# A change to a kernel

A Trainium2 kernel in raw Bass. Each change is traced through the code before it is run; then its result is given, and at the end why.

## The inputs

From the reference program:

~~~python
kernel_name = 'mk_xattn_ffn_d1_seqx_r2_65e051'
~~~

The reference program's inputs, by name, type and shape:

~~~text
x: float32 [32, 256, 512]
ctx_1024: float32 [32, 256, 512]
L0_xattn_Wt: float32 [256, 256]
L0_xattn_Wp: float32 [256, 256]
L0_xattn_Wg: float32 [256, 256]
L0_xattn_Wz: float32 [8, 32, 32]
L0_xattn_gamma: float32 [256]
L0_xattn_beta: float32 [256]
L0_ffn_w_gate: float32 [1408, 512]
L0_ffn_w_up: float32 [1408, 512]
L0_ffn_w_down: float32 [512, 1408]
~~~

## The kernel

This version passes the check below. Parts that the changes do not touch are left out, as marked.

~~~python
from contextlib import ExitStack
import concourse.bass as bass
from concourse import mybir
P = 128
F32 = mybir.dt.float32
F16 = mybir.dt.float16
BF16 = mybir.dt.bfloat16
F32R = mybir.dt.float32r
U32 = mybir.dt.uint32
ALU = mybir.AluOpType
ACT = mybir.ActivationFunctionType
AX_X = mybir.AxisListType.X
BLK = 16
# ... lines 14 to 24 left out
def at_least(eng, sem, n):
    if isinstance(n, int) and n <= 0:
        return
    eng.wait_ge(sem, n)
# ... lines 29 to 31 left out
def build(nc, x, ctx_in, Wt, Wp, Wg, Wz, gamma, beta, w_gate, w_up, w_down, out):
    NB, C, D = x.shape
    H = w_gate.shape[0]
    G = Wz.shape[0]
    CG = C // G
    HT = C // P
    NT = NB * HT
    KD = D // P
    KH = H // P
    GROUPS = 3
# ... lines 42 to 46 left out
    WCOLS = KD * H
# ... lines 48 to 50 left out
    with ExitStack() as stack:
        def sb(name, shape, dt=F32):
            return stack.enter_context(nc.sbuf_tensor(name, shape, dt))
        def psum(name, shape, dt=F32):
            return stack.enter_context(nc.psum_tensor(name, shape, dt))
        def sem(name):
            return stack.enter_context(nc.semaphore(name))
        pairs = psum("pairs", [P, 2, 2, 512])
        work = psum("work", [P, 3, 512])
        tbank = work[:, 0:2].rearrange("p a (k n) -> p a k n", n=P)
        obank = work[:, 2]
        last_bank = [pairs[:, r // 2, r % 2, :] for r in range(GROUPS)]
        w_sum = work[:].rearrange("p a n -> p (a n)")[:, 0:H]
        ubank = psum("ubank", [P, D])
# ... lines 65 to 70 stand in the diff
        floor_col = sb("floor_col", [P, 2])
        gb = sb("gb", [P, 2, HT])
        early = sb("early", [P, 2 * HT * C + HT * CG])
        w_nat = early[:, 0:2 * HT * C].rearrange("p (n h c) -> p n h c", n=2, h=HT)
        wz_nat = early[:, 2 * HT * C:2 * HT * C + HT * CG].rearrange("p (h c) -> p h c", h=HT)
        wz_bd = sb("wz_bd", [P, HT, P])
        wzT = sb("wzT", [P, HT, P])
        wp = sb("wp", [P, HT, C])
        wgT = sb("wgT", [P, HT, C])
        wuT = [sb(f"wuT_{part}", [P, HT, C], F32R) for part in ("hi", "lo")]
        w1 = [[sb(f"w_{n}_{part}", [P, KD, H], F16) for part in ("hi", "lo")] for n in ("gate", "up")]
        w2_parts = sb("w2_parts", [P, 2, KH, D], F16)
# ... lines 83 to 90 stand in the diff
        w_pow = sb("w_pow", [P, 3, 2])
        w_unit = sb("w_unit", [P, 3])
        w_gain = sb("w_gain", [P, 3])
        w_top = sb("w_top", [1, 3])
        ones_row = sb("ones_row", [1, P])
        x_in = sb("x_in", [P, HT, D])
        c_in = sb("c_in", [P, HT, D])
        xc = sb("xc", [P, HT, D])
        q_parts = sb("q_parts", [P, HT, 2, D], F16)
        c_parts = sb("c_parts", [P, HT, 2, D], F16)
        qT = sb("qT", [P, HT, 2, KD, P], F16)
        cT = sb("cT", [P, HT, 2, KD, P], F16)
        c_wide = [sb(f"c_{part}", [P, HT, D], F32R) for part in ("hi", "lo")]
        c_norm = sb("c_norm", [P, 4, HT])
        gram_sb = sb("gram_sb", [P, HT, C])
        ln1_st = sb("ln1_st", [P, HT, 6])
        ln1_mv = sb("ln1_mv", [P, HT, 2])
        ln1_rs = sb("ln1_rs", [P, HT, 2])
        u_sb = sb("u_sb", [P, HT, D])
        u_sum = sb("u_sum", [P, HT, 2])
# ... lines 111 to 116 stand in the diff
        v_sb = sb("v_sb", [P, D])
        x1 = sb("x1", [P, 4, D])
        xn = sb("xn", [P, D])
        xm = sb("xm", [P, D], BF16)
        xq = sb("xq", [P, D])
# ... lines 122 to 128 left out
        hq = sb("hq", [P, H])
# ... lines 130 to 137 left out
        hT = [hT_parts[:, part] for part in range(2)]
        hq_parts = raw[:, 1, 0:H].bitcast(F16).rearrange("p (a k) -> p a k", a=2)
        xq_parts = raw[:, 1, H:H + D].bitcast(F16).rearrange("p (a k) -> p a k", a=2)
# ... lines 141 to 146 stand in the diff
        diag_zeroed = sem("diag_zeroed")
        vectors_loaded = sem("vectors_loaded")
        attw_loaded = sem("attw_loaded")
# ... lines 150 to 173 left out
        w_rest_done = sem("w_rest_done")
# ... lines 175 to 192 left out
        c_fit_ready = sem("c_fit_ready")
        c_turned = sem("c_turned")
# ... lines 195 to 200 stand in the diff
        mixed_done = sem("mixed_done")
        u_done = sem("u_done")
        u_copied = sem("u_copied")
        pg_summed = sem("pg_summed")
# ... lines 205 to 207 left out
        grp_done = sem("grp_done")
        grp_copied = sem("grp_copied")
# ... lines 210 to 212 left out
        aff_steps = sem("aff_steps")
# ... lines 214 to 233 left out
        h_done = sem("h_done")
# ... lines 235 to 284 left out
        ALL_SETS = len(weight_sets)
# ... lines 286 to 290 left out
        def pair_of(j, s, c):
            return int(j * c == 2) if isinstance(j, int) and j < HT else (s + c) % 2
        def gram_bank(b):
# ... lines 294 to 299 stand in the diff
        @block.sync
        def _(sp):
            def load_x(b):
                at_least(sp, q_ready, HT * b)
                sp.dma_start(x_in[:], x_dram[b]).then_inc(x_loaded, 16)
            def load_ctx(b):
                at_least(sp, c_ready, HT * b)
                at_least(sp, xc_ready, HT * b)
                sp.dma_start(c_in[:], c_dram[b]).then_inc(c_loaded, 16)
            def load_raw(f):
                m, n = divmod(f, 2)
                dst = staged_half(f)
                if m == 2:
                    sp.dma_start(dst.rearrange("p (r k) -> p r k", k=H),
                                 raw_dram[m][:, 2 * n:2 * n + 2, :]).then_inc(raw_loaded[f], 16)
                else:
                    r, rest = divmod(HALF, D)
                    whole = dst[:, 0:r * D] if n == 0 else dst[:, rest:]
                    part = dst[:, r * D:] if n == 0 else dst[:, 0:rest]
# ... lines 319 to 324 stand in the diff
                sp.dma_start_transpose(qT[:].rearrange("p h a k n -> p (h a k) n"),
                                       q_parts[:].rearrange("p h a k -> p (h a k)")).then_inc(q_turned, 16)
            def turn_c(b):
                made = HT * b + HT if isinstance(b, int) else sp.to_reg(HT * b + HT)
                wait_apart(sp, minus_made, c_fit_ready, made)
                sp.dma_start_transpose(cT[:].rearrange("p h a k n -> p (h a k) n"),
                                       c_parts[:].rearrange("p h a k -> p (h a k)")).then_inc(c_turned, 16)
            def turn_x(t, s):
                made = t + 1 if isinstance(t, int) else sp.to_reg(t + 1)
                wait_apart(sp, minus_made, x_lo_done, made)
                sp.dma_start_transpose(xT_parts[s][:].rearrange("p a k n -> p (a k) n"),
                                       xq_parts.rearrange("p a k -> p (a k)")).then_inc(x_turned, 16)
            def turn_h(j):
                made = 2 * j + 2 if isinstance(j, int) else sp.to_reg(2 * j + 2)
                wait_apart(sp, minus_made, h_lo_done, made)
                sp.dma_start_transpose(hT_parts[:].rearrange("p a k n -> p (a k) n"),
                                       hq_parts.rearrange("p a k -> p (a k)")).then_inc(h_turned, 16)
            def store(j, s):
                sp.wait_ge(o_ready, j + 1)
                sp.dma_start(o_dram[j], o_sb[:, s, :]).then_inc(o_written[s], 16)
# ... lines 345 to 347 left out
            for dst, w in ((w_nat[:, 0], Wt), (wp[:], Wp), (w_nat[:, 1], Wg)):
                sp.dma_start(dst, w.rearrange("(h p) c -> p h c", p=P)).then_inc(attw_loaded, 16)
            sp.dma_start(wz_nat, Wz.rearrange("(h g) o c -> (g o) h c", h=HT)).then_inc(attw_loaded, 16)
            load_ctx(0)
            with nc.allow_non_contiguous_dma("512 numbers"):
                for n, w in enumerate((gamma, beta)):
                    sp.dma_start(gb[:, n, :], w.rearrange("(h p) -> p h", p=P)).then_inc(vectors_loaded, 16)
# ... lines 355 to 360 left out
            sp.wait_ge(w_rest_done, sets_of_half)
# ... lines 362 to 364 left out
            turn_q(1)
            load_x(2)
# ... lines 367 to 372 stand in the diff
            store(0, 0)
            def body(i):
                more = not isinstance(i, int) or i + 1 < NB
                ahead = not isinstance(i, int) or i + 2 < NB
                j = HT * i
                turn_h(j - 1)
                turn_x(j + 1, 1)
                if ahead:
                    turn_c(i + 2)
                store(j - 1, 1)
                turn_h(j)
                if ahead:
                    turn_q(i + 2)
# ... lines 386 to 392 stand in the diff
            turn_x(NT - 1, 1)
            store(NT - 3, 1)
# ... lines 395 to 397 left out
            for s in range(2):
                sp.wait_ge(o_written[s], 16 * (NT // 2))
        @block.tensor
        def _(pe):
            def gram(b):
# ... lines 403 to 408 stand in the diff
                        for part, qpart in PARTS:
                            mm = pe.matmul(dst[:, s * C:(s + 1) * C].rearrange("p (h n) -> p h n", n=P),
                                           cT[:, s, part, k, :], qT[:, :, qpart, k, :],
                                           start=(k == 0 and part == 0 and qpart == 0), stop=(k == KD - 1 and part == 1))
                mm.then_inc(gram_done, 1)
            def mixed(b):
                pe.wait_ge(gram_copied, HT * b + HT)
                at_least(pe, pg_summed, HT * b)
                dst = mixed_bank(b)
                for s in range(HT):
                    for k in range(HT):
                        mm = pe.matmul(dst[:, s * C:(s + 1) * C], wgT[:, k, s * P:(s + 1) * P], gram_sb[:, k, :],
                                       start=(k == 0), stop=(k == HT - 1))
                mm.then_inc(mixed_done, 1)
# ... lines 423 to 427 left out
            def u_second(b):
                pe.wait_ge(gram_copied, HT * b + HT)
            def u_part(b, s, k, wpart, part):
                mm = pe.matmul(u_bank(b, s), wuT[wpart][:, k, s * P:(s + 1) * P], c_wide[part][:, k, :],
                               start=(k == 0 and wpart == 0 and part == 0), stop=(k == HT - 1 and wpart == 1))
                if k == HT - 1 and wpart == 1:
                    mm.then_inc(u_done, 1)
            def u_rows(b, s):
                if s == 0:
                    u_first(b)
                else:
                    u_second(b)
# ... lines 440 to 454 stand in the diff
                a, b = SPANS[c]
                for k in range(KD):
                    for part, wpart in PARTS:
                        for n in range(2):
                            mm = pe.matmul(pairs[:, pair, n, 0:b - a], xT[s][part][:, k, :],
                                           w1[n][wpart][:, k, a:b],
                                           start=(k == 0 and part == 0 and wpart == 0), stop=(k == KD - 1 and part == 1))
                mm.then_inc(gu_done, 1)
            def hidden_and_u(j, s, c, b):
                pair = pair_of(j, s, c)
                first, last = SPANS[c]
                u_first(b)
                for k in range(KD):
                    if k == KD // 2:
                        u_second(b)
                    for part, wpart in PARTS:
                        for n in range(2):
                            mm = pe.matmul(pairs[:, pair, n, 0:last - first], xT[s][part][:, k, :],
                                           w1[n][wpart][:, k, first:last],
                                           start=(k == 0 and part == 0 and wpart == 0), stop=(k == KD - 1 and part == 1))
                        if k == KD - 1 and part == 1:
                            mm.then_inc(gu_done, 1)
                        u_part(b, k // HT, k % HT, part, wpart)
            def output(j):
                at_least(pe, o_ready, j)
                pe.wait_ge(h_turned, 16 * j + 16)
                for k in range(KH):
                    for part, wpart in PARTS:
                        mm = pe.matmul(obank[:, :], hT[part][:, k, :], w2[wpart][:, k, :],
                                       start=(k == 0 and part == 0 and wpart == 0), stop=(k == KH - 1 and part == 1))
                mm.then_inc(o_done, 1)
            def turn_last(r):
# ... lines 487 to 489 left out
                for k in range(a // P, b // P):
                    mm = pe.transpose(last_bank[r][:, k * P - a:(k + 1) * P - a], hq[:, k * P:(k + 1) * P], ident[:, :])
# ... lines 492 to 498 left out
            def output_lo(r):
                a, b = SPANS[r]
                pe.wait_ge(h_lo_done, 2 * LAST + r + 1)
                for k in range(a // P, b // P):
                    mm = pe.matmul(pairs[:, 1, 1, :], hT[1][:, k, :], w2[0][:, k, :], start=False, stop=(k == KH - 1))
                if r == GROUPS - 1:
                    mm.then_inc(o_done, 1)
            def turn_weights(k):
# ... lines 507 to 509 left out
                for c, col in enumerate(cols):
                    mm = pe.transpose(pairs[:, 1, k % 2, c * P:(c + 1) * P], staged(m, col, P), ident[:, :])
                mm.then_inc(w_turned, 1)
            def turn_again(k):
# ... lines 514 to 518 left out
                pe.matmul(pairs[:, 1, k % 2, 0:len(cols) * P].rearrange("p (c n) -> p c n", n=P), minus_ident[:, :], dst[0],
                          start=False, stop=True).then_inc(w_rest_done, 1)
# ... lines 521 to 531 left out
            pe.wait_ge(ident_made, 2)
            pe.wait_ge(attw_loaded, 64)
            for k in range(HT):
                for s in range(HT):
                    mm = pe.transpose(tbank[:, 0, k * HT + s, :], w_nat[:, 1, s, k * P:(k + 1) * P], ident[:, :])
            mm.then_inc(attw_in_psum, 1)
            pe.wait_ge(diag_made, P // CG)
            for s in range(HT):
                mm = pe.transpose(obank[:, s * P:(s + 1) * P], wz_bd[:, s, :], ident[:, :])
            mm.then_inc(attw_in_psum, 1)
            pe.wait_ge(attw_copied, 2)
            for k in range(HT):
                for s in range(HT):
# ... lines 545 to 553 stand in the diff
            pe.wait_ge(consts_made, 1)
            pe.wait_ge(minus_made, 1)
            unit_read(0)
# ... lines 557 to 559 left out
            mixed(0)
# ... lines 561 to 648 left out
            pe.wait_ge(pg_summed, 4)
# ... lines 650 to 656 left out
            pe.wait_ge(h_done, 4)
            hidden(1, 1, 1)
            pe.wait_ge(w_lo_done, ALL_SETS)
            hidden(1, 1, 2)
            output(0)
            def body(i):
                more = not isinstance(i, int) or i + 1 < NB
                j = HT * i
                if more:
# ... lines 666 to 685 stand in the diff
                pe.wait_ge(h_done, GROUPS * (j + 1))
                hidden(j + 1, 1, 1)
# ... lines 688 to 694 stand in the diff
            pe.wait_ge(h_done, GROUPS * (NT - 3) + 2)
            hidden(NT - 2, 0, 0)
            pe.wait_ge(h_done, GROUPS * (NT - 2))
            hidden(NT - 2, 0, 1)
            pe.wait_ge(h_done, GROUPS * (NT - 2) + 1)
            hidden(NT - 2, 0, 2)
            output(NT - 3)
            pe.wait_ge(x_turned, 16 * (NT - 1) + 16)
            pe.wait_ge(h_done, GROUPS * (NT - 2) + 2)
            hidden(NT - 1, 1, 0)
            pe.wait_ge(h_done, GROUPS * (NT - 1))
            hidden(NT - 1, 1, 1)
            pe.wait_ge(h_done, GROUPS * (NT - 1) + 1)
# ... lines 708 to 719 left out
        def _(act):
# ... lines 721 to 725 left out
                at_least(act, xc_ready, HT * b)
                nc.scalar.dma_start(c_in[:], c_dram[b]).then_inc(c_loaded, 16)
# ... lines 728 to 737 stand in the diff
                nc.scalar.activation(u_sb[:, s, :], u_bank(b, s), ACT.Identity,
                                     accum_out=u_sum[:, s, 0:1]).then_inc(u_copied, 1)
            def u_moments(b, s):
                at_least(act, grp_done, b)
                at_least(act, sq_steps, 2 * b)
                act.wait_ge(u_copied, HT * b + s + 1)
                nc.scalar.activation(rowst[:, s, 1:2], u_sum[:, s, 0:1], ACT.Identity, scale=-1.0 / D).then_inc(u_mean_made, 1)
                act.wait_ge(u_mean_made, HT * b + s + 1)
                nc.scalar.activation(u_bank(b, s), u_sb[:, s, :], ACT.Square, bias=rowst[:, s, 1:2],
                                     accum_out=u_sum[:, s, 1:2]).then_inc(u_squared, 1)
                act.wait_ge(u_squared, HT * b + s + 1)
                nc.scalar.activation(rowst[:, s, 2:3], u_sum[:, s, 1:2], ACT.Identity, scale=1.0 / D).then_inc(rowst_ready, 1)
            def affine(b, s):
                t = HT * b + s
                act.wait_ge(aff_steps, 9 * b + 9)
                at_least(act, x1_ready, t)
                nc.scalar.activation(v_sb[:, :], u_sb[:, s, :], ACT.Identity, bias=att[:, 10, s:s + 1],
                                     scale=att[:, 8, s:s + 1]).then_inc(v_ready, 1)
            def x_hi(t):
                act.wait_ge(xq_ready, t + 1)
                if isinstance(t, int) and t == 0:
                    act.wait_ge(w_rest_done, sets_before(WCH))
                at_least(act, x_turned, 16 * t)
                nc.scalar.copy(xq_parts[:, 0, :], xq[:, :]).then_inc(x_hi_done, 1)
# ... lines 762 to 766 left out
            def ctx_square(b):
                act.wait_ge(c_loaded, 16 * b + 16)
                at_least(act, c_turned, 16 * b)
                for s in range(HT):
                    nc.scalar.activation(c_parts[:, s, 0, :], c_in[:, s, :], ACT.Square, scale=1.0 / CS,
                                         accum_out=c_norm[:, 0, s:s + 1]).then_inc(c_squared, 1)
            def ctx_fit(b):
                act.wait_ge(c_pow_done, b + 1)
                at_least(act, gram_done, b)
                for s in range(HT):
                    nc.scalar.activation(c_parts[:, s, 0, :], c_in[:, s, :], ACT.Identity,
                                         scale=c_norm[:, 2, s:s + 1]).then_inc(c_fit_done, 1)
# ... lines 779 to 798 left out
            def grain_x(t):
                grain(xm[:, :], xn[:, :], x_y_done, t + 1, x_grain_done)
# ... lines 801 to 817 left out
            def weights_lo(k):
                m, cols, _, dst = weight_sets[k]
                act.wait_ge(w_rest_done, k + 1)
# ... lines 821 to 831 left out
            def silu_group(j, s, c):
                act.wait_ge(gu_done, GROUPS * j + c + 1)
                at_least(act, h_done, GROUPS * j + c - 1)
                a, b = SPANS[c]
                nc.scalar.activation(silu[:, (s + c) % 2, 0:b - a], pairs[:, pair_of(j, s, c), 0, 0:b - a], ACT.Silu,
                                     scale=w_unit[:, 0:1]).then_inc(silu_done, 1)
            act.wait_ge(ident_made, 2)
            nc.scalar.activation(minus_ident[:, :], ident[:, :], ACT.Identity, scale=-1.0).then_inc(minus_made, 1)
            act.wait_ge(diag_zeroed, 1)
            act.wait_ge(attw_loaded, 64)
            for r in range(0, P, CG):
                nc.scalar.copy(wz_bd[r:r + CG, :, r:r + CG], wz_nat[r:r + CG]).then_inc(diag_made, 1)
            for n, (dst, src) in enumerate(((wgT, tbank[:, 0].rearrange("p a b -> p (a b)")),
# ... lines 845 to 850 stand in the diff
            weight_grain(0)
            ctx_fit(0)
# ... lines 853 to 978 left out
            def body(i):
                more = not isinstance(i, int) or i + 1 < NB
                ahead = not isinstance(i, int) or i + 2 < NB
                j = HT * i
                if ahead:
                    load_ctx(i + 2)
                    load_x(i + 2)
                if more:
                    gram_copy(i + 1)
                if ahead:
                    ctx_square(i + 2)
                h_hi(j - 1, 0)
# ... lines 991 to 1015 stand in the diff
                silu_group(j + 1, 1, 0)
                silu_group(j + 1, 1, 1)
                if ahead:
                    q_hi(i + 2)
                silu_group(j + 1, 1, 2)
                if more:
# ... lines 1022 to 1028 stand in the diff
            h_hi(NT - 3, 1)
            silu_group(NT - 2, 0, 0)
            grain_x(NT - 1)
            silu_group(NT - 2, 0, 1)
            x_hi(NT - 1)
            silu_group(NT - 2, 0, 2)
# ... lines 1035 to 1037 left out
            silu_group(NT - 1, 1, 0)
# ... lines 1039 to 1047 left out
        def _(dve):
            def to_y(y, src, rinv, done):
                nc.vector.scalar_tensor_tensor(out=blocks(y), in0=blocks(src), scalar=SNAP_BELOW, in1=over_block(rinv),
                                               op0=ALU.mult, op1=ALU.mult).then_inc(done, 1)
            def power(m, y, done):
                nc.vector.tensor_scalar(m.bitcast(U32), y.bitcast(U32), EXPONENT, None, ALU.bitwise_and).then_inc(done, 1)
            def snap_add(y, m, done):
                nc.vector.scalar_tensor_tensor(out=y, in0=m, scalar=GRAIN, in1=y, op0=ALU.max, op1=ALU.add).then_inc(done, 1)
# ... lines 1056 to 1063 left out
            def fp4_scale(dst, amax, done):
                nc.vector.tensor_scalar(dst, amax, SIXTH, TINY, ALU.mult, ALU.max).then_inc(done, 1)
# ... lines 1066 to 1072 left out
            def normalise1(b, s):
                dve.wait_ge(ln1_rstd, b + 1)
                dve.wait_ge(xc_ready, HT * b + s + 1)
                nc.vector.tensor_scalar(x_in[:, s, :], x_in[:, s, :], ln1_mv[:, s, 0:1], ln1_rs[:, s, 1:2],
                                        ALU.subtract, ALU.mult).then_inc(q_norm, 1)
            def ctx_power(b):
# ... lines 1079 to 1082 left out
                at_least(dve, gram_copied, HT * b)
                nc.vector.reciprocal(c_norm[:, 3, :], c_norm[:, 2, :]).then_inc(c_inv_done, 1)
            def sum_pg(b, s):
                dve.wait_ge(mixed_done, b + 1)
                at_least(dve, grp_done, b)
                bank = mixed_bank(b)[:, s * C:(s + 1) * C]
                nc.vector.scalar_tensor_tensor(out=bank, in0=bank, scalar=1.0, in1=wp[:, s, :],
                                               op0=ALU.mult, op1=ALU.mult, accum_out=rowst[:, s, 0:1]).then_inc(pg_summed, 1)
# ... lines 1091 to 1097 stand in the diff
                nc.vector.tensor_tensor(att[:, 11, :], ubank[:, 6:8], grp[:, :, 2], ALU.add).then_inc(w_ready, 1)
            def residual(t, s):
# ... lines 1100 to 1105 stand in the diff
                nc.vector.bn_stats(ln2_st[:, :], x1[:, t % 4, :]).then_inc(ln2_stats, 1)
            def x1_mean(t):
                wait_apart(dve, diag_zeroed, ln2_stats, t + 1)
                nc.vector.bn_aggr(ln2_mv[:, :], ln2_st[:, :]).then_inc(ln2_mean, 1)
            def normalise2(t):
                dve.wait_ge(ln2_rstd, t + 1)
                at_least(dve, xq_ready, t)
                nc.vector.tensor_scalar(xn[:, :], x1[:, t % 4, :], ln2_mv[:, 0:1], ln2_rs[:, 1:2],
                                        ALU.subtract, ALU.mult).then_inc(xn_ready, 1)
# ... lines 1115 to 1226 left out
            def emit(j, s, written):
                dve.wait_ge(o_done, j + 1)
                dve.wait_ge(o_unit_done, j + 1)
                at_least(dve, o_written[s], written)
                nc.vector.scalar_tensor_tensor(out=o_sb[:, s, :], in0=obank[:, :], scalar=o_unit[:, s:s + 1],
                                               in1=x1[:, (j + 4) % 4, :], op0=ALU.mult, op1=ALU.add).then_inc(o_ready, 1)
# ... lines 1233 to 1401 left out
            emit(0, 0, 0)
            def body(i):
                more = not isinstance(i, int) or i + 1 < NB
                ahead = not isinstance(i, int) or i + 2 < NB
                j = HT * i
                normalise2(j + 1)
                h_snap_add(j - 1)
                h_snap_back(j - 1)
# ... lines 1410 to 1417 stand in the diff
                if ahead:
# ... lines 1419 to 1448 stand in the diff
                if more:
                    x1_mean(j + 2)
# ... lines 1451 to 1455 left out
                if more:
# ... lines 1457 to 1472 left out
                if more:
# ... lines 1474 to 1479 left out
                if more:
                    x1_mean(j + 3)
# ... lines 1482 to 1488 stand in the diff
            h_snap_back(NT - 3)
            h_quant(NT - 3, 0)
# ... lines 1491 to 1544 left out
        def _(pool):
            nc.gpsimd.memset(wz_bd[:], 0.0).then_inc(diag_zeroed, 1)
            nc.gpsimd.memset(ident[:], 0.0).then_inc(ident_made, 1)
            pool.wait_ge(ident_made, 1)
            nc.gpsimd.affine_select(out=ident[:], in_=ident[:], compare_op=ALU.not_equal, fill=1.0, base=0,
                                    pattern=[[-1, P]], channel_multiplier=1).then_inc(ident_made, 1)
            nc.gpsimd.memset(minus_half[:], -0.5).then_inc(ident_made, 1)
            nc.gpsimd.memset(eps_col[:], EPS).then_inc(ident_made, 1)
            nc.gpsimd.memset(shrink_col[:], 1.0 / (CS * CS)).then_inc(ident_made, 1)
# ... lines 1554 to 1563 stand in the diff
                pool.wait_ge(eps_done, count)
                nc.gpsimd.tensor_tensor(dst, var_eps, minus_half[:, 0:n], ALU.pow).then_inc(done, 1)
            def ln1(b):
                pool.wait_ge(ln1_mean, HT * b + HT)
                nc.gpsimd.tensor_tensor(ln1_rs[:, :, 0], ln1_mv[:, :, 1], eps_col[:, :], ALU.add).then_inc(ln1_eps, 1)
                at_least(pool, q_norm, HT * b)
                pool.wait_ge(ln1_eps, b + 1)
                nc.gpsimd.tensor_tensor(ln1_rs[:, :, 0], ln1_rs[:, :, 0], shrink_col[:, :], ALU.mult).then_inc(ln1_shrunk, 1)
                inverse_root(ln1_rs[:, :, 1], ln1_rs[:, :, 0], HT, b + 1, ln1_shrunk, ln1_rstd)
            def add_ctx(b, s):
# ... lines 1574 to 1576 left out
                nc.gpsimd.tensor_tensor(xc[:, s, :], x_in[:, s, :], c_in[:, s, :], ALU.add).then_inc(xc_ready, 1)
            def ctx_root(b):
                pool.wait_ge(c_squared, HT * b + HT)
                at_least(pool, c_pow_done, b)
                nc.gpsimd.tensor_tensor(c_norm[:, 1, :], c_norm[:, 0, :], floor_col[:, :], ALU.add).then_inc(c_floored, 1)
# ... lines 1582 to 1584 left out
                nc.gpsimd.tensor_tensor(c_wide[1][:, s, :], c_in[:, s, :], c_wide[0][:, s, :].bitcast(F32),
                                        ALU.subtract).then_inc(c_ready, 1)
            def q_lo(b, s):
# ... lines 1588 to 1595 stand in the diff
                nc.gpsimd.tensor_scalar(att[:, 2, :], grp[:, :, 0], SCALE * CG / CS, None, ALU.mult).then_inc(aff_steps, 1)
                pool.wait_ge(sq_steps, 2 * b + 1)
                nc.gpsimd.tensor_tensor(att[:, 1, :], att[:, 0, :], att[:, 0, :], ALU.mult).then_inc(sq_steps, 1)
                pool.wait_ge(aff_steps, 9 * b + 1)
                nc.gpsimd.tensor_tensor(att[:, 3, :], att[:, 2, :], att[:, 2, :], ALU.mult).then_inc(aff_steps, 1)
                nc.gpsimd.tensor_tensor(att[:, 4, :], att[:, 2, :], gb[:, 0, :], ALU.mult).then_inc(aff_steps, 1)
            def columns_affine(b):
                pool.wait_ge(w_ready, b + 1)
                pool.wait_ge(aff_steps, 9 * b + 3)
                nc.gpsimd.tensor_tensor(att[:, 5, :], att[:, 11, :], att[:, 3, :], ALU.mult).then_inc(aff_steps, 1)
                pool.wait_ge(aff_steps, 9 * b + 4)
                nc.gpsimd.tensor_tensor(att[:, 7, :], att[:, 5, :], eps_col[:, :], ALU.add).then_inc(aff_steps, 1)
                pool.wait_ge(aff_steps, 9 * b + 5)
                nc.gpsimd.tensor_tensor(att[:, 6, :], att[:, 7, :], minus_half[:, :], ALU.pow).then_inc(aff_steps, 1)
                pool.wait_ge(aff_steps, 9 * b + 6)
                nc.gpsimd.tensor_tensor(att[:, 8, :], att[:, 4, :], att[:, 6, :], ALU.mult).then_inc(aff_steps, 1)
                pool.wait_ge(aff_steps, 9 * b + 7)
                nc.gpsimd.tensor_tensor(att[:, 9, :], grp[:, :, 1], att[:, 8, :], ALU.mult).then_inc(aff_steps, 1)
                pool.wait_ge(aff_steps, 9 * b + 8)
                nc.gpsimd.tensor_tensor(att[:, 10, :], gb[:, 1, :], att[:, 9, :], ALU.add).then_inc(aff_steps, 1)
            def root2(t):
                pool.wait_ge(ln2_mean, t + 1)
                nc.gpsimd.tensor_tensor(ln2_rs[:, 0:1], ln2_mv[:, 1:2], eps_col[:, 0:1], ALU.add).then_inc(ln2_eps, 1)
# ... lines 1619 to 1691 left out
            q_lo(2, 1)
            root2(3)
# ... lines 1694 to 1701 stand in the diff
                columns_affine(i + 1)
                if ahead:
                    ctx_lo(i + 2, 1)
                    add_ctx(i + 2, 0)
                    ln1(i + 2)
                root2(j + 2)
                if ahead:
                    add_ctx(i + 2, 1)
# ... lines 1710 to 1716 stand in the diff
        "L0_xattn_beta", "L0_ffn_w_gate", "L0_ffn_w_up", "L0_ffn_w_down"]
def kernel(**inputs):
# ... lines 1719 to 1732 left out
~~~

## The check

Each version is built for the chip and then run in the instruction-level simulator with its race detector on. The run must end, and the outputs must be finite and agree with the reference within bounds. A version can fail by a data race, a semaphore race, a deadlock, NaN or inf, wrong values, a read of memory that it has not written, or a refusal by the build. The simulator fills memory that was never written with NaN and refuses most reads of bytes that still belong to an earlier tile.

## Change 1, to the kernel above

~~~diff
--- before.py
+++ after.py
@@ -65,6 +65,8 @@
         ident = sb("ident", [P, P])
         minus_ident = sb("minus_ident", [P, P], F16)
         gmean = sb("gmean", [P, P])
+        ones_all = sb("ones_all", [P, P])
+        own_group = sb("own_group", [P, P // CG])
         minus_half = sb("minus_half", [P, 2])
         eps_col = sb("eps_col", [P, 2])
         shrink_col = sb("shrink_col", [P, 2])
@@ -83,8 +85,9 @@
         w2 = [w2_parts[:, part] for part in range(2)]
         up_staged = w2_parts[:].rearrange("p a k n -> p (a k n)").bitcast(F32)
         raw = sb("raw", [P, 3, HALF])
-        w_rinv = [sb(f"w_rinv{n}", [P, WCOLS // BLK]) for n in range(2)]
-        w_scale = [sb(f"w_scale{n}", [P, WCOLS // BLK]) for n in range(2)]
+        w_small_parts = sb("w_small_parts", [P, 4, WCOLS // BLK])
+        w_rinv = [w_small_parts[:, n] for n in range(2)]
+        w_scale = [w_small_parts[:, 2 + n] for n in range(2)]
         wm = [sb(f"wm{n}", [P, H], BF16)[:, :] for n in range(2)]
         hm = wm[0]
         w_max = sb("w_max", [P, 3])
@@ -111,6 +114,8 @@
         rowst = sb("rowst", [P, HT, 3])
         grp = sb("grp", [P, HT, 3])
         att = sb("att", [P, 12, HT])
+        att_part = sb("att_part", [P, G])
+        att_own = sb("att_own", [P, HT, P // CG])
         ln2_st = sb("ln2_st", [P, 6])
         ln2_mv = sb("ln2_mv", [P, 2])
         ln2_rs = sb("ln2_rs", [P, 2])
@@ -141,6 +146,15 @@
         o_sb = raw[:, 2, 0:2 * D].rearrange("p (a b) -> p a b", a=2)
         HPIECES = ((0, H // 2), (H // 2, H))
         LAST = NT - 1
+        AW = HT * C
+        pg_low = raw[:, 0, 0:5 * AW].rearrange("p (g n) -> p g n", g=5)
+        pg_high = raw[:, 2, 2 * D:2 * D + 3 * AW].rearrange("p (g n) -> p g n", g=3)
+        pg_dram = nc.dram_tensor("pg_kept", [P, G, AW], F32).ap()
+        w_small_row = w_small_parts[:].rearrange("p a b -> p (a b)")
+        products = [wgT[:].rearrange("p a b -> p (a b)"), w_small_row[:, 0:AW], w_small_row[:, AW:2 * AW],
+                    raw[:, 1, H + D:H + D + AW]]
+        RING = len(products)
+        OLD = 2
         first_hm = hT_parts[:, 0].rearrange("p k n -> p (k n)").bitcast(BF16)
         consts_made = sem("consts_made")
         ident_made = sem("ident_made")
@@ -195,6 +209,14 @@
         c_hi_done = sem("c_hi_done")
         c_ready = sem("c_ready")
         attw_split = sem("attw_split")
+        pg_in_psum = sem("pg_in_psum")
+        pg_copied = sem("pg_copied")
+        pg_saved = sem("pg_saved")
+        pg_loaded = sem("pg_loaded")
+        product_made = sem("product_made")
+        product_summed = sem("product_summed")
+        own_masked = sem("own_masked")
+        own_picked = sem("own_picked")
         xc_ready = sem("xc_ready")
         gram_done = sem("gram_done")
         gram_copied = sem("gram_copied")
@@ -294,6 +316,14 @@
             return pairs[:, 0, 0, :] if isinstance(b, int) and b < 2 else work[:, 0, :]
         def mixed_bank(b):
             return pairs[:, 0, 1, :] if isinstance(b, int) and b < 2 else work[:, 1, :]
+        def pg_weights(g):
+            return pg_low[:, g] if g < 5 else pg_high[:, g - 5]
+        def pg_staged(g):
+            return x1[:, g, :] if g < 4 else (h, hq)[(g - 4) // 2][:, (g % 2) * AW:(g % 2) * AW + AW]
+        def pg_bank(g):
+            return (pairs[:, 0, 0, :], pairs[:, 0, 1, :], work[:, 1, :], pairs[:, 1, 1, :])[g % 4]
+        def sums_before(b):
+            return G * (b - OLD)
         def u_bank(b, s):
             return gram_bank(b) if s else ubank[:, :]
         block = stack.enter_context(nc.Block())
@@ -319,6 +349,11 @@
                     sp.dma_start(whole.rearrange("p (r k) -> p r k", k=D),
                                  raw_dram[m][:, n * (r + 1):n * (r + 1) + r, :]).then_inc(raw_loaded[f], 16)
                     sp.dma_start(part, raw_dram[m][:, r, n * rest:(n + 1) * rest]).then_inc(raw_loaded[f], 16)
+            def load_pg():
+                sp.wait_ge(pg_saved, 48)
+                sp.wait_ge(w_rest_done, ALL_SETS)
+                sp.dma_start(pg_low, pg_dram[:, 0:5, :]).then_inc(pg_loaded, 16)
+                sp.dma_start(pg_high, pg_dram[:, 5:G, :]).then_inc(pg_loaded, 16)
             def turn_q(b):
                 made = HT * b + HT if isinstance(b, int) else sp.to_reg(HT * b + HT)
                 wait_apart(sp, minus_made, q_ready, made)
@@ -367,6 +402,7 @@
             turn_x(1, 1)
             load_ctx(2)
             turn_h(0)
+            load_pg()
             turn_c(2)
             turn_q(2)
             turn_x(2, 0)
@@ -386,7 +422,8 @@
                 if more:
                     turn_x(j + 2, 0)
                 store(j, 0)
-            with sp.Fori(1, NB - 2) as i:
+            body(1)
+            with sp.Fori(2, NB - 2) as i:
                 body(i)
             body(NB - 2)
             turn_h(NT - 3)
@@ -403,6 +440,8 @@
                 pe.wait_ge(c_turned, 16 * b + 16)
                 pe.wait_ge(q_turned, 16 * b + 16)
                 at_least(pe, rowst_ready, HT * b)
+                if isinstance(b, int) and b == 0:
+                    pe.wait_ge(pg_copied, G)
                 dst = gram_bank(b)
                 for s in range(HT):
                     for k in range(KD):
@@ -440,15 +479,32 @@
                 for k in range(HT):
                     for wpart, part in PARTS:
                         u_part(b, s, k, wpart, part)
+            def pg_matrix(g0):
+                for s in range(HT):
+                    for g in range(g0, g0 + P // CG):
+                        if s == 0 and g >= 4:
+                            pe.wait_ge(pg_copied, g - 3)
+                        a = g % 4 * CG
+                        mm = pe.matmul(pg_bank(g)[:, s * C:(s + 1) * C], w_nat[a:a + CG, 1, g // 4, s * P:(s + 1) * P],
+                                       wp[a:a + CG, g // 4, :], start=True, stop=True)
+                        if s == HT - 1:
+                            mm.then_inc(pg_in_psum, 1)
             def group_means(b):
                 pe.wait_ge(u_copied, HT * b + HT)
-                pe.wait_ge(pg_summed, HT * b + HT)
                 pe.wait_ge(rowst_ready, HT * b + HT)
-                pe.matmul(ubank[:, 0:6], gmean[:, :], rowst[:].rearrange("p h n -> p (h n)"), start=True,
-                          stop=True).then_inc(grp_done, 1)
+                if isinstance(b, int) and b < OLD:
+                    pe.wait_ge(pg_summed, HT * b + HT)
+                    pe.matmul(ubank[:, 0:6], gmean[:, :], rowst[:].rearrange("p h n -> p (h n)"), start=True,
+                              stop=True).then_inc(grp_done, 1)
+                    return
+                pe.wait_ge(product_summed, sums_before(b) + G)
+                pe.matmul(ubank[:, 0:2 * HT], gmean[:, :], rowst[:, :, 1:3], start=True, stop=True)
+                pe.matmul(ubank[:, 8:8 + G], ones_all[:, :], att_part[:, :], start=True, stop=True).then_inc(grp_done, 1)
             def group_spread(b):
                 pe.wait_ge(sq_steps, 2 * b + 2)
                 pe.wait_ge(grp_copied, b + 1)
+                if not isinstance(b, int) or b >= OLD:
+                    pe.wait_ge(own_picked, b - OLD + 1)
                 pe.matmul(ubank[:, 6:8], gmean[:, :], att[:, 1, :], start=True, stop=True).then_inc(spread_done, 1)
             def hidden(j, s, c):
                 pair = pair_of(j, s, c)
@@ -545,9 +601,12 @@
                     mm = pe.matmul(pairs[:, 1, 0, (k * HT + s) * P:(k * HT + s + 1) * P], w_nat[:, 0, s, k * P:(k + 1) * P], wzT[:, s, :],
                                    start=True, stop=True)
             mm.then_inc(attw_in_psum, 1)
+            pg_matrix(0)
+            pg_matrix(4)
             pe.wait_ge(ones_made, 1)
             top_of_rows(0)
             spread_top(0)
+            pe.wait_ge(pg_copied, G)
             turn_weights(0)
             turn_weights(1)
             pe.wait_ge(attw_split, 1)
@@ -666,20 +725,19 @@
                     gram(i + 1)
                 pe.wait_ge(x_turned, 16 * (j) + 16)
                 pe.wait_ge(h_done, GROUPS * (j - 1) + 2)
-                if more:
-                    hidden_and_u(j, 0, 0, i + 1)
-                    mixed(i + 1)
+                hidden(j, 0, 0)
+                pe.wait_ge(h_done, GROUPS * (j))
+                if more:
+                    hidden_and_u(j, 0, 1, i + 1)
                 else:
-                    hidden(j, 0, 0)
-                pe.wait_ge(h_done, GROUPS * (j))
-                hidden(j, 0, 1)
-                if more:
-                    group_means(i + 1)
+                    hidden(j, 0, 1)
                 pe.wait_ge(h_done, GROUPS * (j) + 1)
                 hidden(j, 0, 2)
                 if more:
+                    group_means(i + 1)
+                output(j - 1)
+                if more:
                     group_spread(i + 1)
-                output(j - 1)
                 pe.wait_ge(x_turned, 16 * (j + 1) + 16)
                 pe.wait_ge(h_done, GROUPS * (j) + 2)
                 hidden(j + 1, 1, 0)
@@ -688,7 +746,8 @@
                 pe.wait_ge(h_done, GROUPS * (j + 1) + 1)
                 hidden(j + 1, 1, 2)
                 output(j)
-            with pe.Fori(1, NB - 2) as i:
+            body(1)
+            with pe.Fori(2, NB - 2) as i:
                 body(i)
             body(NB - 2)
             pe.wait_ge(x_turned, 16 * (NT - 2) + 16)
@@ -728,10 +787,27 @@
             def gram_copy(b):
                 act.wait_ge(gram_done, b + 1)
                 act.wait_ge(c_inv_done, b + 1)
-                at_least(act, mixed_done, b)
+                if isinstance(b, int) and b <= OLD:
+                    at_least(act, mixed_done, b)
+                else:
+                    act.wait_ge(product_made, sums_before(b))
                 for s in range(HT):
                     nc.scalar.activation(gram_sb[:, s, :], gram_bank(b)[:, s * C:(s + 1) * C], ACT.Identity,
                                          scale=c_norm[:, 3, s:s + 1]).then_inc(gram_copied, 1)
+            def copy_pg(g):
+                act.wait_ge(pg_in_psum, g + 1)
+                nc.scalar.copy(pg_staged(g), pg_bank(g)).then_inc(pg_copied, 1)
+            def save_pg():
+                act.wait_ge(pg_copied, G)
+                nc.scalar.dma_start(pg_dram[:, 0:4, :], x1[:]).then_inc(pg_saved, 16)
+                for n, kept in enumerate((h, hq)):
+                    nc.scalar.dma_start(pg_dram[:, 4 + 2 * n:6 + 2 * n, :],
+                                        kept[:, 0:2 * AW].rearrange("p (g n) -> p g n", g=2)).then_inc(pg_saved, 16)
+            def sum_product(b, g):
+                act.wait_ge(product_made, sums_before(b) + g + 1)
+                act.wait_ge(grp_done, b)
+                nc.scalar.activation(products[g % RING], products[g % RING], ACT.Identity,
+                                     accum_out=att_part[:, g:g + 1]).then_inc(product_summed, 1)
             def copy_u(b, s):
                 act.wait_ge(u_done, HT * b + s + 1)
                 at_least(act, v_ready, HT * (b - 1) + s + 1)
@@ -845,6 +921,9 @@
                                             (wzT, obank[:, 0:HT * P]), (wuT[0], pairs[:, 1, 0, :]))):
                 act.wait_ge(attw_in_psum, n + 1)
                 nc.scalar.copy(dst[:, :, :].rearrange("p a b -> p (a b)"), src).then_inc(attw_copied, 1)
+            for g in range(G):
+                copy_pg(g)
+            save_pg()
             act.wait_ge(consts_made, 1)
             ctx_square(0)
             act.wait_ge(attw_split, 1)
@@ -991,25 +1070,34 @@
                 h_hi(j - 1, 1)
                 silu_group(j, 0, 0)
                 if more:
+                    sum_product(i + 1, 0)
+                    sum_product(i + 1, 1)
+                    sum_product(i + 1, 2)
+                grain_x(j + 1)
+                if more:
+                    sum_product(i + 1, 3)
+                if ahead:
+                    ctx_fit(i + 2)
+                x_hi(j + 1)
+                if more:
+                    sum_product(i + 1, 4)
                     copy_u(i + 1, 0)
                     copy_u(i + 1, 1)
+                silu_group(j, 0, 1)
+                if more:
                     u_moments(i + 1, 0)
-                grain_x(j + 1)
-                if more:
+                    sum_product(i + 1, 5)
                     u_moments(i + 1, 1)
-                if ahead:
-                    ctx_fit(i + 2)
-                silu_group(j, 0, 1)
-                x_hi(j + 1)
+                    sum_product(i + 1, 6)
+                    sum_product(i + 1, 7)
                 if ahead:
                     ctx_hi(i + 2)
                 silu_group(j, 0, 2)
-                if more:
-                    affine(i + 1, 0)
                 if ahead:
                     ctx_fit_lo(i + 2)
                 grain_h(j)
                 if more:
+                    affine(i + 1, 0)
                     affine(i + 1, 1)
                 h_hi(j, 0)
                 h_hi(j, 1)
@@ -1022,7 +1110,8 @@
                     grain_x(j + 2)
                     x_hi(j + 2)
                 grain_h(j + 1)
-            with act.Fori(1, NB - 2) as i:
+            body(1)
+            with act.Fori(2, NB - 2) as i:
                 body(i)
             body(NB - 2)
             h_hi(NT - 3, 0)
@@ -1091,7 +1180,19 @@
             def copy_group(b):
                 dve.wait_ge(grp_done, b + 1)
                 at_least(dve, aff_steps, 9 * b)
-                nc.vector.tensor_copy(grp[:].rearrange("p h n -> p (h n)"), ubank[:, 0:6]).then_inc(grp_copied, 1)
+                if isinstance(b, int) and b < OLD:
+                    nc.vector.tensor_copy(grp[:].rearrange("p h n -> p (h n)"), ubank[:, 0:6]).then_inc(grp_copied, 1)
+                    return
+                nc.vector.tensor_copy(grp[:, :, 1:3],
+                                      ubank[:, 0:2 * HT].rearrange("p (h n) -> p h n", h=HT)).then_inc(grp_copied, 1)
+            def own_att(b):
+                dve.wait_ge(grp_done, b + 1)
+                at_least(dve, aff_steps, 9 * b)
+                nc.vector.tensor_tensor(att_own[:, :, :], ubank[:, 8:8 + G].rearrange("p (h g) -> p h g", h=HT),
+                                        own_group[:, :].unsqueeze(1).to_broadcast([P, HT, P // CG]),
+                                        ALU.mult).then_inc(own_masked, 1)
+                dve.wait_ge(own_masked, b - OLD + 1)
+                nc.vector.tensor_reduce(grp[:, :, 0], att_own[:, :, :], AX_X, ALU.add).then_inc(own_picked, 1)
             def variance(b):
                 dve.wait_ge(spread_done, b + 1)
                 at_least(dve, aff_steps, 9 * b)
@@ -1100,6 +1201,8 @@
                 dve.wait_ge(v_ready, t + 1)
                 dve.wait_ge(xc_ready, t + 1)
                 at_least(dve, o_ready, t - 3)
+                if isinstance(t, int) and t == 0:
+                    dve.wait_ge(pg_saved, 48)
                 nc.vector.tensor_tensor(x1[:, t % 4, :], v_sb[:, :], xc[:, s, :], ALU.add).then_inc(x1_ready, 1)
             def x1_moments(t):
                 wait_apart(dve, diag_zeroed, x1_ready, t + 1)
@@ -1410,8 +1513,6 @@
                 h_quant(j - 1, 0)
                 x_first(j + 1)
                 h_quant(j - 1, 1)
-                if more:
-                    sum_pg(i + 1, 0)
                 h_lo(j - 1, 0)
                 x_scales(j + 1)
                 x_y(j + 1)
@@ -1419,30 +1520,28 @@
                     ln1_moments(i + 2, 0)
                     ctx_power(i + 2)
                 gated(j, 0, 0)
-                if more:
-                    sum_pg(i + 1, 1)
                 h_lo(j - 1, 1)
                 x_add(j + 1)
                 x_back(j + 1)
-                if more:
-                    copy_group(i + 1)
                 x_quant(j + 1)
                 x_lo(j + 1)
                 gated(j, 0, 1)
                 if ahead:
                     ln1_moments(i + 2, 1)
-                if more:
-                    variance(i + 1)
-                if ahead:
                     ln1_means(i + 2)
                 gated(j, 0, 2)
+                if more:
+                    copy_group(i + 1)
+                    own_att(i + 1)
                 h_first(j)
                 h_scales(j, 0)
                 h_units(j, 0)
                 h_y(j)
+                emit(j - 1, 1, 16 * (i - 1))
+                if more:
+                    variance(i + 1)
                 if more:
                     residual(j + 2, 0)
-                emit(j - 1, 1, 16 * (i - 1))
                 if more:
                     x1_moments(j + 2)
                 h_snap_add(j)
@@ -1482,7 +1581,8 @@
                 h_y(j + 1)
                 emit(j, 0, 16 * i)
                 h_units(j + 1, 1)
-            with dve.Fori(1, NB - 2) as i:
+            body(1)
+            with dve.Fori(2, NB - 2) as i:
                 body(i)
             body(NB - 2)
             h_snap_add(NT - 3)
@@ -1554,10 +1654,13 @@
             nc.gpsimd.memset(floor_col[:], FLOOR).then_inc(ident_made, 1)
             nc.gpsimd.memset(ones_row[:], 1.0).then_inc(ones_made, 1)
             nc.gpsimd.memset(gmean[:], 0.0).then_inc(ident_made, 1)
-            pool.wait_ge(ident_made, 7)
+            nc.gpsimd.memset(ones_all[:], 1.0).then_inc(ident_made, 1)
+            nc.gpsimd.memset(own_group[:], 0.0).then_inc(ident_made, 1)
+            pool.wait_ge(ident_made, 9)
             for g in range(P // CG):
                 a, b = g * CG, (g + 1) * CG
-                made = nc.gpsimd.memset(gmean[a:b, a:b], 1.0 / CG)
+                nc.gpsimd.memset(gmean[a:b, a:b], 1.0 / CG)
+                made = nc.gpsimd.memset(own_group[a:b, g:g + 1], 1.0 / CG)
             made.then_inc(consts_made, 1)
             pool.wait_ge(consts_made, 1)
             def inverse_root(dst, var_eps, n, count, eps_done, done):
@@ -1588,8 +1691,18 @@
                 pool.wait_ge(q_hi_done, b + 1)
                 nc.gpsimd.tensor_tensor(q_parts[:, s, 1, :], x_in[:, s, :], q_parts[:, s, 0, :],
                                         ALU.subtract).then_inc(q_ready, 1)
+            def product(b, g):
+                pool.wait_ge(gram_copied, HT * b + HT)
+                if isinstance(b, int) and b == OLD:
+                    pool.wait_ge(pg_loaded, 32)
+                    pool.wait_ge(mixed_done, OLD)
+                at_least(pool, product_summed, sums_before(b) + g + 1 - RING)
+                nc.gpsimd.tensor_tensor(products[g % RING], gram_sb[:].rearrange("p h n -> p (h n)"), pg_weights(g),
+                                        ALU.mult).then_inc(product_made, 1)
             def columns(b):
                 pool.wait_ge(grp_copied, b + 1)
+                if not isinstance(b, int) or b >= OLD:
+                    pool.wait_ge(own_picked, b - OLD + 1)
                 at_least(pool, w_ready, b)
                 at_least(pool, v_ready, HT * b)
                 nc.gpsimd.tensor_tensor(att[:, 0, :], rowst[:, :, 1], grp[:, :, 1], ALU.subtract).then_inc(sq_steps, 1)
@@ -1694,8 +1807,12 @@
             def body(i):
                 ahead = not isinstance(i, int) or i + 2 < NB
                 j = HT * i
+                for g in range(3):
+                    product(i + 1, g)
                 if ahead:
                     ctx_root(i + 2)
+                for g in range(3, G):
+                    product(i + 1, g)
                 columns(i + 1)
                 if ahead:
                     ctx_lo(i + 2, 0)
@@ -1710,7 +1827,8 @@
                     q_lo(i + 2, 0)
                     q_lo(i + 2, 1)
                 root2(j + 3)
-            with pool.Fori(1, NB - 2) as i:
+            body(1)
+            with pool.Fori(2, NB - 2) as i:
                 body(i)
             body(NB - 2)
 _INS = ["x", "ctx_1024", "L0_xattn_Wt", "L0_xattn_Wp", "L0_xattn_Wg", "L0_xattn_Wz", "L0_xattn_gamma",
~~~

### Trace

1. The hunks in order.
 - New tiles are `ones_all`, `own_group`, `att_part` and `att_own`. `w_rinv`/`w_scale` become slices of `w_small_parts`.
 - Aliases: `pg_low` on `raw[:,0]`, `pg_high` on `raw[:,2]` past `o_sb`, and a four-slot `products` ring on `wgT`, the small weights and a tail of `raw[:,1]`. DRAM `pg_kept` and eight semaphores are new.
 - Helpers: `pg_staged` uses x1, h and hq; `pg_bank` uses four banks.
 - SP gets `load_pg`. PE gets `pg_matrix`, a new `group_means`, and u moved to group 1. ACT gets `copy_pg`, `save_pg`, `sum_product` and a new order.
 - DVE drops `sum_pg` in the body and gains `own_att`. Pool gains `product` and more memsets, on `ones_all` and `own_group`. The loops start at 2 after `body(1)`.

2. Sizes. `pg_low` holds 5 groups and `pg_high` 3, so G=8. A bank of 512 floats equals AW=HT*C, and with C=HT*128 this gives HT=2, C=256, CG=32, D=512. The non-zero `rest` with HALF=2H suggests H=1408, HALF=2816. Then 5*512=2560 fits, 2*512+1536=2560 fits, and H+D+512=2432 fits. The small weights hold 4*352=1408 floats, at least 1024. `h` and `hq` need 1024 of 1408. All views are in bounds under that H.

3. Is the algebra the same? `pg_matrix` forms, for group g, the sum over its 32 rows of Wg[c,k]*Wp[c,n], at column s*C+n with k=s*128+p. `gram_sb[p,s,n]` has the same layout. Multiplying and summing over free and partitions gives the group's total of the old row sums. `own_group` holds 1/32 on the owning column, so `own_att` gives the mean that `gmean` gave. For h=0 the groups are columns 8 to 11, for h=1 12 to 15, matching `"p (h g) -> p h g"`. Equal up to rounding.

4. `pg_matrix` banks. Group g uses row strip g%4 and bank g%4, so different row tiles never share a bank. The PSUM page of the Trainium skill says a second `start` clears bits, not data, so the s=0 columns survive s=1. Reuse at g=4..7 waits `pg_copied` 1..4, the count after copy g-4. `gram(0)` and `turn_weights(0)` wait for all 8.

5. Could `w_sum`, which spans `work[:,1]`, be overwritten before its copy? Its users are left out. ACT places `weight_grain(0)` after all eight copies, so a use following the grain is ordered; a use before it cannot be seen.

6. Staging. x1, h and hq are filled by ACT, and three DMAs raise `pg_saved` to 48. `residual(0)` waits 48 before touching x1, and the later `gated` writes of h follow on DVE. Whether h or hq also serve the weight phase is in lines left out. `load_pg` waits the full 48, so the DRAM read follows the landed writes, and `w_rest_done` at ALL_SETS before reusing raw.

7. Ring slots at first use. `product(2,0)` waits `pg_loaded` 32, which carries the end of the weight turns, so the small weights and raw tail are free. It also waits `mixed_done` 2, after `mixed(1)`, the last reader of `wgT`. `mixed(2)` is gone, since `body(1)` already handles b=2.

8. Counts for b=2: `product_made` 1..8; Pool waits summed g+1-4, so g=4 needs 1 and g=7 needs 4. For b=3: base 8, g=0 needs 5. `gram_copy(3)` waits made 8, covering all reads of `gram_sb`; `gram_copy(2)` uses `mixed_done` 2. `sum_product` waits `grp_done` b, so `att_part` is not overwritten before its matmul. The final trip b=NB-1 is the same arithmetic with integers.

9. ubank. `group_means` waits `u_copied`, `rowst_ready` and the eight sums. DVE reads 0:4 and 8:16, then `group_spread` waits `grp_copied` and `own_picked` before writing 6:8, so PE never writes the bank during those reads. `rowst[:,:,0]` is not read any more for b>=2. `columns` waits `own_picked` before `grp[:,:,0]` is used.

10. Pairs. `hidden(j,0,0)` on pair 0 waits 3(j-1)+2; `hidden_and_u(j,0,1)` on pair 1 waits 3j; `hidden(j,0,2)` waits 3j+1. For j=2 these are 5, 6 and 7, the frees of (1,1), (1,2) and (2,0) in (tile, group). Moving u from group 0 to 1 removes no wait.

11. Cycles in the body? ACT takes sums 0..2 after `silu_group(j,0,0)`, then `grain_x`, sum 3, `ctx_fit`, `x_hi`, sum 4, `copy_u`, then `silu_group(j,0,1)`. `x_hi` needs DVE's `x_quant`, behind `gated(j,0,0)`, already fed. `copy_u` needs `hidden_and_u`, which needs no later silu. Sums 5..7 precede `silu_group(j,0,2)`; its `gated` precedes `copy_group`. PE reaches means after `hidden(j,0,2)`, whose wait is 3j+1, so it closes.

12. The tail: `emit(j-1)` needs `output(j-1)`, placed before the spread. `variance` needs the spread, which needs Pool's `columns`, fed by DVE's earlier `own_att`. `affine(i+1,0)` follows `grain_h(j)`, fed by `h_y(j)` before `variance`. `residual(j+2,0)` then gets v. No loop of waits appears.

13. Operands. Pool touches SBUF only; `own_att` has one PSUM input. The matmul `ubank[:, 0:2 * HT]` from `rowst[:, :, 1:3]` pairs a flat [P,4] output with a [P,2,2] moving view. In `gram` the output is rearranged to match. The element count is 4 on both sides; whether the builder also compares ranks is not supported by any printed line.

14. Constants. `ident_made` gains counts 8 and 9 after the old seven, so earlier thresholds hold. `consts_made` follows the wait for 9, covering `ones_all`.

15. Weighing: no printed line yields a certain fault. The riskiest access is the ring's write over `wgT` and the small weights, closed by `pool.wait_ge(mixed_done, OLD)` and `pool.wait_ge(pg_loaded, 32)`. The remaining doubts are hidden scratch aliases and the shape pairing of step 13. A pass is the forecast.

Verdict before the run: it passes the check (chance of passing: 71 in 100).

### Result

The version passed the check.

## Why change 1 passed

A near version failed with a data race:

~~~text
RaceCondition: Serialization hazard (Pool instruction with Q7 core 0 writing SBUF partitions 32-47 then Pool instruction with Q7 core 2 writing SBUF partitions 32-47): the earlier instruction is Pool instruction #16 and engine Pool is only synchronized with Pool instructions through #14 when the current instruction issues; two Q7 cores both reading, or both writing, the same 16 SBUF partitions at the same time can corrupt data and hang the Pool engine (seen on trn2 hardware). Make the Pool engine wait for the earlier instruction's completion before it issues the current one.
Earlier instruction:
[cut]
~~~

From that version to this one:

~~~diff
--- before.py
+++ after.py
@@ -1655,13 +1655,11 @@
             nc.gpsimd.memset(ones_row[:], 1.0).then_inc(ones_made, 1)
             nc.gpsimd.memset(gmean[:], 0.0).then_inc(ident_made, 1)
-            pool.wait_ge(ident_made, 7)
+            nc.gpsimd.memset(ones_all[:], 1.0).then_inc(ident_made, 1)
+            nc.gpsimd.memset(own_group[:], 0.0).then_inc(ident_made, 1)
+            pool.wait_ge(ident_made, 9)
             for g in range(P // CG):
                 a, b = g * CG, (g + 1) * CG
-                made = nc.gpsimd.memset(gmean[a:b, a:b], 1.0 / CG)
-            nc.gpsimd.memset(ones_all[:], 1.0)
-            nc.gpsimd.memset(own_group[:], 0.0).then_inc(ident_made, 1)
-            pool.wait_ge(ident_made, 8)
-            for g in range(P // CG):
-                made = nc.gpsimd.memset(own_group[g * CG:(g + 1) * CG, g:g + 1], 1.0 / CG)
+                nc.gpsimd.memset(gmean[a:b, a:b], 1.0 / CG)
+                made = nc.gpsimd.memset(own_group[a:b, g:g + 1], 1.0 / CG)
             made.then_inc(consts_made, 1)
             pool.wait_ge(consts_made, 1)
~~~

The place most easily broken is Pool's setup of its constants. With G=8 and four groups per 128 partitions, CG is 32, so each `nc.gpsimd.memset(own_group[a:b, g:g + 1], 1.0 / CG)` starts at partition 32g. Cores are counted from the operand's start partition, so core 0 of a memset starting at 32 writes 32-47, which core 2 writes in a memset starting at 0.

The near version issued full-width `nc.gpsimd.memset(ones_all[:], 1.0)` and the `own_group` zeroing after the offset `gmean` memsets with no wait between. The message reports that pattern: core 0, then core 2, both writing 32-47, with Pool synchronized only through #14 while the earlier instruction is #16. The earlier one can only be the `gmean` memset at 32-63, and the later one is the `ones_all` memset or the `own_group` zeroing; the printed part of the message does not name them.

Here both full-width memsets come first, each counted on `ident_made`, and `pool.wait_ge(ident_made, 9)` waits for them before any offset write. The offset memsets that follow cover 32 partitions each, disjoint between groups; the two of one group share a start, so each core meets only its own partitions. `pool.wait_ge(consts_made, 1)` follows the last one. The deciding rule comes from the message; the GPSIMD page supports only that consecutive Pool instructions are no barrier between cores.

On a chip. No chip run of this version is shown, and a pass in the simulator leaves that open.

The trace in hindsight. Step 14 touched the deciding line, "`consts_made` follows the wait for 9", but only as a count; it never asked which Q7 core writes which partitions. The real risk was therefore closed only in part.

Recount: the memsets and `affine_select` counted before the wait are seven old plus two, so 9 is right.



Steps 5 and 6 left users of `w_sum`, h and hq to lines left out. H=1408, which step 2 only "suggests", is given by the printed shape of `L0_ffn_w_gate`. The pass settles the doubt of step 13 for the builder, and shows no race reported on the aliases of steps 5 and 6.

To carry over. When a change adds Pool memsets beside Pool memsets that start at another partition, work out each Q7 core's partitions from each operand's start and find the wait between the two kinds.
